# A change to a kernel

A Trainium2 kernel in Tile for eight cores. Each change is traced through the code before it is run; then its result is given, and at the end why.

## The inputs

From the reference program:

~~~python
kernel_name = 'mk_seq_preln_d1_jaxref_r2_0fa339'
~~~

The reference program's inputs, by name, type and shape, before any split over the cores:

~~~text
L0_attn_x: bfloat16 [2, 4096, 512]
L0_attn_ln_gamma: bfloat16 [512]
L0_attn_ln_beta: bfloat16 [512]
L0_attn_W_in: bfloat16 [2048, 512]
L0_attn_conv_w: bfloat16 [1024, 1, 4]
L0_attn_conv_b: bfloat16 [1024]
L0_attn_A_log: bfloat16 [1024, 16]
L0_attn_D_param: bfloat16 [1024]
L0_attn_W_xproj: bfloat16 [33, 1024]
L0_attn_W_dt: bfloat16 [1024, 33]
L0_attn_b_dt: bfloat16 [1024]
L0_attn_W_out: bfloat16 [512, 1024]
L0_ffn_cond: bfloat16 [4, 2048, 256]
L0_ffn_mask: bfloat16 [4, 2048]
L0_ffn_W_shared: bfloat16 [512, 512]
L0_ffn_W_expert: bfloat16 [512, 512]
L0_ffn_W_gate: bfloat16 [512, 7]
L0_ffn_bias: bfloat16 [512]
~~~

## The kernel

This version passes the check below.

~~~python
from concourse import mybir
import concourse.bass as bass
DT = mybir.dt
ALU = mybir.AluOpType
ACTF = mybir.ActivationFunctionType
AX = mybir.AxisListType
BF = DT.bfloat16
FP = DT.float32
T = 512
NCH = 8
NS = 16
EPS = 1e-5
CH4 = ("core_b", "hbm")
def input_shard_spec():
    return {
        "L0_attn_conv_w": (CH4, None, None),
        "L0_attn_conv_b": (CH4,),
        "L0_attn_A_log": (CH4, None),
        "L0_attn_D_param": (CH4,),
        "L0_attn_W_dt": (CH4, None),
        "L0_attn_b_dt": (CH4,),
        "L0_attn_W_xproj": (None, CH4),
        "L0_attn_W_out": (None, CH4),
    }
def kernel(tc, ins, outs):
    nc = tc.nc
    V, S, G, PE = nc.vector, nc.scalar, nc.gpsimd, nc.tensor
    x_in = ins["L0_attn_x"]
    out = outs[0]
    pid = nc.partition_id()
    b = pid // 4
    q = pid % 4
    xgd = [nc.dram_tensor(f"xgd{c}", [8, 128, 512], BF) for c in range(NCH)]
    cd = [nc.dram_tensor(f"cd{c}", [NS, T], BF) for c in range(NCH)]
    og = [nc.dram_tensor(f"og{c}", [8, 128, 512], BF) for c in range(NCH)]
    import contextlib
    with contextlib.ExitStack() as es:
        cp = es.enter_context(tc.tile_pool(name="const", bufs=1))
        pers = es.enter_context(tc.tile_pool(name="pers", bufs=1))
        wk = es.enter_context(tc.tile_pool(name="wk", bufs=2))
        sm = es.enter_context(tc.tile_pool(name="sm", bufs=4))
        ap_ = es.enter_context(tc.tile_pool(name="ap", bufs=4))
        gp = es.enter_context(tc.tile_pool(name="gp", bufs=3))
        psw = es.enter_context(tc.psum_pool(name="psw", bufs=3))
        psy = es.enter_context(tc.psum_pool(name="psy", bufs=2))
        psm = es.enter_context(tc.psum_pool(name="psm", bufs=3))
        rvd = [nc.dram_tensor(f"rvd{c}", [128, 8, 256], BF) for c in range(NCH - 1)]
        rlast = pers.tile([128, 8, 256], BF, name="rlast")
        recv = rvd + [rlast]
        g0 = [pers.tile([128, T], BF, name="g0B"), pers.tile([128, T], BF, name="g0C"), pers.tile([8, T], BF, name="g0D")]
        xpd = [nc.dram_tensor(f"xpd{c}", [8, 33, T], BF) for c in range(NCH)]
        idf = cp.tile([128, 128], FP, name="idf")
        ident = cp.tile([128, 128], BF, name="ident")
        G.memset(idf[:], 1.0)
        G.affine_select(out=idf[:], in_=idf[:], pattern=[[-1, 128]], compare_op=ALU.is_equal,
                        fill=0.0, base=0, channel_multiplier=1)
        V.tensor_copy(out=ident[:], in_=idf[:])
        dmat = cp.tile([128, 129], BF, name="dmat")
        V.memset(dmat[:], 0.0)
        V.tensor_copy(out=dmat[:, 1:129], in_=idf[:])
        V.tensor_sub(out=dmat[:, 0:128], in0=dmat[:, 0:128], in1=ident[:])
        drep = cp.tile([128, 129, NS], BF, name="drep")
        V.tensor_copy(out=drep[:], in_=dmat[:].unsqueeze(2).to_broadcast([128, 129, NS]))
        mhalf = cp.tile([128, 4], FP, name="mhalf")
        V.memset(mhalf[:], -0.5)
        ones1 = cp.tile([1, 128], BF, name="ones1")
        V.memset(ones1[:], 1.0)
        def load(shape, src, name, eng=None, dt=BF):
            t = cp.tile(shape, dt, name=name)
            (eng or nc.sync).dma_start(out=t[:], in_=src)
            return t
        def x_own_tile(t, tok):
            nc.sync.dma_start(out=t, in_=x_in[bass.ds(b, 1), tok, :].rearrange("o p f -> (o p) f"))
        def ln_tiles(xts):
            n = len(xts)
            mv = sm.tile([128, 4, 2], FP, name="mv")
            for i, xt in enumerate(xts):
                st = sm.tile([128, 6], FP, name="bst")
                V.bn_stats(out=st[:], in_=xt[:])
                V.bn_aggr(out=mv[:, i, :], in_=st[:])
            vv = sm.tile([128, 4], FP, name="vv")
            V.tensor_scalar(out=vv[:, 0:n], in0=mv[:, 0:n, 1], scalar1=1.0 + EPS, scalar2=EPS * EPS,
                            op0=ALU.mult, op1=ALU.add)
            rs = sm.tile([128, 4], FP, name="rs")
            G.tensor_tensor(out=rs[:, 0:n], in0=vv[:, 0:n], in1=mhalf[:, 0:n], op=ALU.pow)
            res = []
            for i, xt in enumerate(xts):
                xn = wk.tile([128, 512], BF, name="xn")
                V.tensor_scalar(out=xn[:], in0=xt[:], scalar1=mv[:, i, 0:1], scalar2=rs[:, i:i + 1],
                                op0=ALU.subtract, op1=ALU.mult)
                tp = psm.tile([128, 4, 128], BF, name="tp", tag="mm")
                for k in range(4):
                    PE.transpose(out=tp[:, k, :], in_=xn[:, k * 128:(k + 1) * 128], identity=ident[:])
                res.append(tp)
            return res
        x0 = [wk.tile([128, 512], BF, name="x0", tag="xt", bufs=4) for j in range(4)]
        for j in range(4):
            x_own_tile(x0[j][:], slice(j * 128, (j + 1) * 128))
        win = wk.tile([128, 4, 512], BF, name="win", tag="wnat", bufs=1)
        W_in = ins["L0_attn_W_in"]
        nc.scalar.dma_start(out=win[:, 0:2, :], in_=W_in[bass.ds(q * 256, 256), :].rearrange("(m p) k -> p m k", p=128))
        nc.scalar.dma_start(out=win[:, 2:4, :], in_=W_in[bass.ds(q * 256 + 1024, 256), :].rearrange("(m p) k -> p m k", p=128))
        gam = load([128, 4], ins["L0_attn_ln_gamma"][:].rearrange("(k p) -> p k", p=128), "gam")
        bet = load([128, 4], ins["L0_attn_ln_beta"][:].rearrange("(k p) -> p k", p=128), "bet")
        cw = load([128, 2, 4], ins["L0_attn_conv_w"][:].rearrange("(m p) o k -> p m (o k)", p=128), "cw")
        cb = load([128, 2], ins["L0_attn_conv_b"][:].rearrange("(m p) -> p m", p=128), "cb")
        al = load([128, 2, NS], ins["L0_attn_A_log"][:].rearrange("(m p) n -> p m n", p=128), "al")
        dp = load([128, 2], ins["L0_attn_D_param"][:].rearrange("(m p) -> p m", p=128), "dp")
        wdt = load([128, 2, 33], ins["L0_attn_W_dt"][:].rearrange("(m p) k -> p m k", p=128), "wdt")
        bdt = load([128, 2], ins["L0_attn_b_dt"][:].rearrange("(m p) -> p m", p=128), "bdt")
        wxp = load([33, 256], ins["L0_attn_W_xproj"][:], "wxp")
        wout = load([128, 4, 256], ins["L0_attn_W_out"][:].rearrange("(j p) d -> p j d", p=128), "wout")
        wg = load([128, 4, 7], ins["L0_ffn_W_gate"][:].rearrange("(k p) e -> p k e", p=128), "wg")
        fb = load([1, 512], ins["L0_ffn_bias"][:].rearrange("(o f) -> o f", o=1), "fb")
        def f32(src, shape, name):
            t = cp.tile(shape, FP, name=name)
            V.tensor_copy(out=t[:], in_=src)
            return t
        gamf = f32(gam[:], [128, 4], "gamf")
        cbf = f32(cb[:], [128, 2], "cbf")
        cwf = f32(cw[:], [128, 2, 4], "cwf")
        dpf = f32(dp[:], [128, 2], "dpf")
        bdtf = f32(bdt[:], [128, 2], "bdtf")
        A = cp.tile([128, 2, NS], FP, name="A")
        S.activation(A[:], al[:], ACTF.Exp)
        V.tensor_scalar(out=A[:], in0=A[:], scalar1=-1.0, scalar2=None, op0=ALU.mult)
        Ab = cp.tile([128, 2, NS], FP, name="Ab")
        V.tensor_scalar(out=Ab[:], in0=A[:], scalar1=0.001, scalar2=None, op0=ALU.mult)
        iA = cp.tile([128, 2, NS], FP, name="iA")
        V.tensor_scalar(out=iA[:], in0=A[:], scalar1=1e-8, scalar2=None, op0=ALU.add)
        V.reciprocal(out=iA[:], in_=iA[:])
        iAb = cp.tile([128, 2, NS], BF, name="iAb")
        V.tensor_copy(out=iAb[:], in_=iA[:])
        iAr = cp.tile([128, 2, NS], FP, name="iAr")
        V.tensor_copy(out=iAr[:], in_=iAb[:])
        wt = cp.tile([128, 4, 4, 128], BF, name="wt")
        biasx = cp.tile([128, 4], FP, name="biasx")
        bps = psm.tile([128, 4], FP, name="bps", tag="mm")
        for k in range(4):
            tp = psm.tile([128, 4, 128], BF, name="tp", tag="mm")
            for m in range(4):
                PE.transpose(out=tp[:, m, :], in_=win[:, m, k * 128:(k + 1) * 128], identity=ident[:])
            wraw = wk.tile([128, 4, 128], BF, name="wraw", bufs=1)
            S.copy(wraw[:], tp[:])
            V.tensor_scalar(out=wt[:, k, :, :], in0=wraw[:], scalar1=gamf[:, k:k + 1], scalar2=None, op0=ALU.mult)
            for m in range(4):
                PE.matmul(bps[:, m:m + 1], lhsT=wraw[:, m, :], rhs=bet[:, k:k + 1], start=(k == 0 and m == 0),
                          stop=(k == 3 and m == 3), skip_group_check=True)
        V.tensor_copy(out=biasx[:], in_=bps[:])
        cdg = cp.tile([128, 2, 4, 128], BF, name="cdg")
        idg = cp.tile([128, 2, NS, 128], BF, name="idg")
        for m in range(2):
            for k in range(4):
                V.tensor_scalar(out=cdg[:, m, k, :], in0=ident[:], scalar1=cwf[:, m, k:k + 1], scalar2=None, op0=ALU.mult)
        wxT = cp.tile([128, 2, 33], BF, name="wxT")
        tp = psm.tile([128, 2, 34], BF, name="tpx", tag="mm")
        for m in range(2):
            PE.transpose(out=tp[:, m, 0:33], in_=wxp[:, m * 128:(m + 1) * 128], identity=ident[0:33, 0:33])
        V.tensor_copy(out=wxT[:], in_=tp[:, :, 0:33])
        selF = cp.tile([128, NS], FP, name="selF")
        V.tensor_reduce(out=selF[:], in_=idf[:].rearrange("p (r n) -> p n r", n=NS), axis=AX.X, op=ALU.add)
        bp2 = cp.tile([128, 2], FP, name="bp2")
        V.tensor_reduce(out=bp2[:], in_=idf[:].rearrange("p (h r) -> p h r", h=2), axis=AX.X, op=ALU.add)
        b82 = cp.tile([8, 2], FP, name="b82")
        V.tensor_reduce(out=b82[:], in_=idf[0:8, 0:8].rearrange("p (h r) -> p h r", h=2), axis=AX.X, op=ALU.add)
        pm = cp.tile([128, 1], FP, name="pm")
        V.tensor_copy(out=pm[:], in_=bp2[:, bass.ds(b, 1)])
        pm8 = cp.tile([8, 1], FP, name="pm8")
        V.tensor_copy(out=pm8[:], in_=b82[:, bass.ds(b, 1)])
        sel = cp.tile([128, NS], BF, name="sel")
        V.tensor_scalar(out=sel[:], in0=selF[:], scalar1=pm[:, 0:1], scalar2=None, op0=ALU.mult)
        wdB = cp.tile([128, 2, 128], BF, name="wdB")
        wdC = cp.tile([128, 2, 128], BF, name="wdC")
        wd0 = cp.tile([8, 2, 128], BF, name="wd0")
        for m in range(2):
            for o, dst in ((1, wdB), (17, wdC)):
                rep = wk.tile([128, 8, NS], BF, name="rep", bufs=1)
                V.tensor_copy(out=rep[:], in_=wdt[:, m, o:o + NS].unsqueeze(1).to_broadcast([128, 8, NS]))
                tp = psm.tile([128, 128], BF, name="tpw", tag="mm")
                PE.transpose(out=tp[:], in_=rep[:].rearrange("p r n -> p (r n)"), identity=ident[:])
                V.tensor_scalar(out=dst[:, m, :], in0=tp[:], scalar1=pm[:, 0:1], scalar2=None, op0=ALU.mult)
            rep0 = wk.tile([128, 8], BF, name="rep0")
            V.tensor_copy(out=rep0[:], in_=wdt[:, m, 0:1].to_broadcast([128, 8]))
            tp = psm.tile([8, 128], BF, name="tpw0", tag="mm")
            PE.transpose(out=tp[:], in_=rep0[:], identity=ident[:])
            V.tensor_scalar(out=wd0[:, m, :], in0=tp[:], scalar1=pm8[:, 0:1], scalar2=None, op0=ALU.mult)
        iAT = cp.tile([NS, 2, 128], BF, name="iAT")
        for m in range(2):
            tp = psm.tile([NS, 128], BF, name="tpi", tag="mm")
            PE.transpose(out=tp[:], in_=iAb[:, m, :], identity=ident[:])
            V.tensor_copy(out=iAT[:, m, :], in_=tp[:])
        woT = cp.tile([128, 2, 512], BF, name="woT")
        wsT = cp.tile([128, 4, 512], BF, name="wsT")
        weT = cp.tile([128, 4, 512], BF, name="weT")
        carry = [cp.tile([128, NS], BF, name=f"carry{m}") for m in range(2)]
        def late_weights():
            for m in range(2):
                for n in range(NS):
                    G.tensor_scalar(out=idg[:, m, n, :], in0=ident[:], scalar1=iAr[:, m, n:n + 1], scalar2=0.0,
                                    op0=ALU.mult, op1=ALU.add)
        def ffn_weights():
            for m in range(2):
                tp = psm.tile([128, 4, 128], BF, name="tp", tag="mm")
                for j in range(4):
                    PE.transpose(out=tp[:, j, :], in_=wout[:, j, m * 128:(m + 1) * 128], identity=ident[:])
                S.copy(woT[:, m, :], tp[:].rearrange("p a b -> p (a b)"))
                yield
            for nm, dst in (("L0_ffn_W_shared", wsT), ("L0_ffn_W_expert", weT)):
                src = wk.tile([128, 4, 512], BF, name="wffn", tag="wnat", bufs=1)
                nc.sync.dma_start(out=src[:], in_=ins[nm][:].rearrange("(j p) k -> p j k", p=128))
                for k in range(4):
                    tp = psm.tile([128, 4, 128], BF, name="tp", tag="mm")
                    for j in range(4):
                        PE.transpose(out=tp[:, j, :], in_=src[:, j, k * 128:(k + 1) * 128], identity=ident[:])
                    S.copy(dst[:, k, :], tp[:].rearrange("p a b -> p (a b)"))
                    yield
        cc = es.enter_context(tc.collective(
            replica_groups=[list(range(8))],
            shared_outs=[t[:] for t in recv + g0 + xgd[1:] + xpd[1:] + og], sems=4 * NCH))
        sems = cc.sems
        st = [dict() for _ in range(NCH)]
        def fe0(c):
            d = st[c]
            xt = wk.tile([128, 512], BF, name="xt", tag="xt", bufs=4)
            nc.sync.dma_start(out=xt[:], in_=x_in[bass.ds(b, 1), bass.ds(q * 128 + c * T, 128), :].rearrange("o p f -> (o p) f"))
            yield
            (tp,) = ln_tiles([xt])
            snd = wk.tile([128, 512], BF, name="xsnd", bufs=1)
            S.copy(snd[:], tp[:].rearrange("p a b -> p (a b)"))
            yield
            n = cc.remote_dma_broadcast_einops(xgd[c][:], snd[:], remote_sem=sems[4 * c], repeat="R p f -> S R p f")
            cc.wait_inc(sems[4 * c], n, acquire=[xgd[c][:]])
            xnT = wk.tile([128, 4, 4, 128], BF, name="xnT", bufs=2)
            nc.sync.dma_start(out=xnT[:].rearrange("p j k t -> p j (k t)"),
                              in_=xgd[c][bass.ds(b * 4, 4)].rearrange("j p f -> p j f"))
            d["xnT"] = xnT
            yield
        def fe1(c):
            d = st[c]
            xnT = d["xnT"]
            xpre = wk.tile([128, 2, T + 3], BF, name="xpre", bufs=2)
            d["xpre"] = xpre
            if c == 0:
                V.memset(xpre[:, :, 0:3], 0.0)
            else:
                G.tensor_copy(out=xpre[:, :, 0:3], in_=st[c - 1]["xpre"][:, :, T:T + 3])
            for m in range(2):
                ps = psm.tile([128, T], FP, name="ps_in", tag="mm")
                for k in range(4):
                    PE.matmul(ps[:], lhsT=wt[:, k, m, :], rhs=xnT[:, :, k, :], start=(k == 0), stop=(k == 3))
                S.activation(xpre[:, m, 3:T + 3], ps[:], ACTF.Identity, bias=biasx[:, m:m + 1])
                yield
            xs = wk.tile([128, 2, T], BF, name="xs", bufs=3)
            zs = wk.tile([128, 2, T], BF, name="zs", bufs=3)
            d["xs"], d["zs"] = xs, zs
            for m in range(2):
                ps = psm.tile([128, T], FP, name="ps_cv", tag="mm")
                for k in range(4):
                    PE.matmul(ps[:], lhsT=cdg[:, m, k, :], rhs=xpre[:, m, k:k + T], start=(k == 0), stop=(k == 3))
                S.activation(xs[:, m, :], ps[:], ACTF.Silu, bias=cbf[:, m:m + 1])
            for m in range(2):
                ps = psm.tile([128, T], FP, name="ps_z", tag="mm")
                for k in range(4):
                    PE.matmul(ps[:], lhsT=wt[:, k, 2 + m, :], rhs=xnT[:, :, k, :], start=(k == 0), stop=(k == 3))
                S.activation(zs[:, m, :], ps[:], ACTF.Silu, bias=biasx[:, 2 + m:3 + m])
            yield
            ps = psm.tile([33, T], FP, name="ps_xp", tag="mm")
            for m in range(2):
                PE.matmul(ps[:], lhsT=wxT[:, m, :], rhs=xs[:, m, :], start=(m == 0), stop=(m == 1))
            xpb = wk.tile([33, T], BF, name="xpb", bufs=1)
            S.copy(xpb[:], ps[:])
            sem = sems[4 * c + 1]
            if c == 0:
                d["g"] = g0
                n = 0
                for t, lo, hi in ((g0[0], 1, 17), (g0[1], 17, 33), (g0[2], 0, 1)):
                    n += cc.remote_dma_broadcast_einops(t[:], xpb[lo:hi, :], remote_sem=sem, repeat="R p f -> S (R p) f")
                cc.wait_inc(sem, n, acquire=[t[:] for t in g0])
            else:
                n = cc.remote_dma_broadcast_einops(xpd[c][:], xpb[:], remote_sem=sem, repeat="R p f -> S R p f")
                cc.wait_inc(sem, n, acquire=[xpd[c][:]])
                gb = wk.tile([128, T], BF, name="gb")
                gc = wk.tile([128, T], BF, name="gc")
                gd = wk.tile([8, T], BF, name="gd")
                d["g"] = [gb, gc, gd]
                for r in range(8):
                    nc.sync.dma_start(out=gb[r * 16:r * 16 + 16, :], in_=xpd[c][r, 1:17, :])
                    nc.sync.dma_start(out=gc[r * 16:r * 16 + 16, :], in_=xpd[c][r, 17:33, :])
                nc.sync.dma_start(out=gd[:], in_=xpd[c][:, 0, :])
            yield
            tp = psm.tile([128, 4, 2, 128], BF, name="tp_xT", tag="mm")
            for i in range(4):
                for m in range(2):
                    PE.transpose(out=tp[:, i, m, :], in_=xs[:, m, i * 128:(i + 1) * 128], identity=ident[:])
            xT = wk.tile([128, 4, 2, 128], BF, name="xT", bufs=3)
            S.copy(xT[:], tp[:])
            d["xT"] = xT
            yield
        def fe2(c):
            d = st[c]
            gB, gC, gD = d["g"]
            psc = psm.tile([NS, T], FP, name="ps_c", tag="mm")
            PE.matmul(psc[:], lhsT=sel[:], rhs=gC[:], start=True, stop=True)
            crow = wk.tile([NS, T], BF, name="crow", bufs=1)
            S.copy(crow[:], psc[:])
            nc.sync.dma_start(out=cd[c][:], in_=crow[:])
            d["crow"] = crow
            yield
            dtt = wk.tile([128, 2, T], FP, name="dtt")
            d["dt"] = dtt
            for m in range(2):
                ps = psm.tile([128, T], FP, name="ps_dt", tag="mm")
                PE.matmul(ps[:], lhsT=wdB[:, m, :], rhs=gB[:], start=True, stop=False)
                PE.matmul(ps[:], lhsT=wdC[:, m, :], rhs=gC[:], start=False, stop=False)
                PE.matmul(ps[:], lhsT=wd0[:, m, :], rhs=gD[:], start=False, stop=True)
                S.activation(dtt[:, m, :], ps[:], ACTF.Softplus, bias=bdtf[:, m:m + 1])
            yield
            psb = psm.tile([128, 4, NS], FP, name="ps_bt", tag="mm")
            for i in range(4):
                PE.matmul(psb[:, i, :], lhsT=gB[:, i * 128:(i + 1) * 128], rhs=sel[:], start=True, stop=True,
                          skip_group_check=True)
            bT = wk.tile([128, 4, NS], BF, name="bT")
            V.tensor_copy(out=bT[:], in_=psb[:])
            bd = wk.tile([128, 4, 129, NS], BF, name="bd")
            d["bd"] = bd
            for i in range(4):
                V.tensor_tensor(out=bd[:, i], in0=drep[:], in1=bT[:, i, :].unsqueeze(1).to_broadcast([128, 129, NS]), op=ALU.mult)
                yield
            psb2 = psm.tile([NS, T], FP, name="ps_b", tag="mm")
            PE.matmul(psb2[:], lhsT=sel[:], rhs=gB[:], start=True, stop=True)
            cbp = wk.tile([NS, T], BF, name="cbp", bufs=1)
            V.tensor_tensor(out=cbp[:], in0=psb2[:], in1=crow[:], op=ALU.mult)
            xg = wk.tile([128, 2, T], BF, name="xg")
            d["xg"] = xg
            yield
            for m in range(2):
                ps = psm.tile([128, T], FP, name="ps_g", tag="mm")
                PE.matmul(ps[:], lhsT=iAT[:, m, :], rhs=cbp[:], start=True, stop=True)
                V.scalar_tensor_tensor(out=xg[:, m, :], in0=ps[:], scalar=dpf[:, m:m + 1], in1=d["xs"][:, m, :],
                                       op0=ALU.add, op1=ALU.mult)
                yield
        def load_cbc(c, ng):
            t = wk.tile([128, 4, T], BF, name="cbc", bufs=4)
            nc.sync.dma_start(out=t[:].rearrange("p n t -> p (n t)"),
                              in_=cd[c][ng * 4:ng * 4 + 4, :].rearrange("n t -> (n t)").partition_broadcast(128))
            st[c].setdefault("cbc", {})[ng] = t
        def scan(c, step):
            d = st[c]
            yz = wk.tile([128, 2, T], BF, name="yz")
            d["yz"] = yz
            for m in range(2):
                yp = psy.tile([128, T], FP, name="yp")
                for ng in range(4):
                    if m == 0 and c == 0:
                        load_cbc(c, ng)
                    if m == 1 and c + 1 < NCH:
                        pass
                    gt = gp.tile([128, 4, T], BF, name="gt")
                    for k in range(4):
                        n = ng * 4 + k
                        wp = psw.tile([128, T], FP, name="wp")
                        for i in range(4):
                            w = 129 if i < 3 else 128
                            PE.matmul(wp[:, i * 128:i * 128 + w], lhsT=d["xT"][:, i, m, :], rhs=d["bd"][:, i, 0:w, n],
                                      start=(i == 0), stop=(i == 3 and c == 0), skip_group_check=True)
                        if c > 0:
                            p = st[c - 1]
                            PE.matmul(wp[:, 0:1], lhsT=p["xT"][:, 3, m, :], rhs=p["bd"][:, 3, 128:129, n],
                                      start=False, stop=True, skip_group_check=True)
                        a = ap_.tile([128, T], FP, name="a")
                        S.activation(a[:], d["dt"][:, m, :], ACTF.Exp, scale=A[:, m, n:n + 1], bias=Ab[:, m, n:n + 1])
                        V.tensor_tensor_scan(out=gt[:, k, :], data0=wp[:], data1=a[:],
                                             initial=(0.0 if c == 0 else carry[m][:, n:n + 1]), op0=ALU.add, op1=ALU.mult)
                        step()
                    if c < NCH - 1:
                        G.tensor_copy(out=carry[m][:, ng * 4:ng * 4 + 4], in_=gt[:, :, T - 1])
                    cg = gp.tile([128, 4, T], BF, name="cg", bufs=2)
                    G.tensor_tensor(out=cg[:], in0=gt[:], in1=d["cbc"][ng][:], op=ALU.mult)
                    for k in range(4):
                        n = ng * 4 + k
                        PE.matmul(yp[:], lhsT=idg[:, m, n, :], rhs=cg[:, k, :], start=(n == 0), stop=False)
                PE.matmul(yp[:], lhsT=ident[:], rhs=d["xg"][:, m, :], start=False, stop=True)
                V.tensor_tensor(out=yz[:, m, :], in0=yp[:], in1=d["zs"][:, m, :], op=ALU.mult)
            if c + 1 < NCH:
                for ng in range(4):
                    load_cbc(c + 1, ng)
        def be1(c):
            d = st[c]
            snd = wk.tile([128, 8, 4, 64], BF, name="snd", bufs=1)
            for j in range(4):
                ps = psm.tile([128, T], FP, name="ps_o", tag="mm")
                for m in range(2):
                    PE.matmul(ps[:], lhsT=woT[:, m, j * 128:(j + 1) * 128], rhs=d["yz"][:, m, :], start=(m == 0), stop=(m == 1))
                S.copy(snd[:, :, j, :], ps[:].rearrange("p (s t) -> p s t", s=8))
                yield
            n = cc.remote_dma_broadcast_einops(recv[c][:], snd[:].rearrange("p s j t -> p s (j t)"), remote_sem=sems[4 * c + 2],
                                               rearrange="R p S f -> S p R f")
            cc.wait_inc(sems[4 * c + 2], n, acquire=[recv[c][:]])
            yield
        def be2(c):
            xr = wk.tile([128, 512], BF, name="xr", bufs=1)
            for h in range(2):
                nc.sync.dma_start(out=xr[h * 64:(h + 1) * 64, :], in_=x_in[h, bass.ds(pid * 64 + c * T, 64), :])
            yield
            ps = psm.tile([128, 512], FP, name="ps_x2", tag="mm")
            PE.matmul(ps[:], lhsT=ident[:], rhs=xr[:], start=True, stop=False, skip_group_check=True)
            if c < NCH - 1:
                rt = wk.tile([128, 8, 256], BF, name="rt", bufs=1)
                nc.sync.dma_start(out=rt[:], in_=recv[c][:])
            else:
                rt = rlast
            rv = rt[:].rearrange("p r (j t) -> p r j t", j=4)
            for h in range(2):
                for r in range(4):
                    for j in range(4):
                        PE.matmul(ps[h * 64:(h + 1) * 64, j * 128:(j + 1) * 128], lhsT=rv[:, h * 4 + r, j, :], rhs=ident[:],
                                  start=False, stop=(h == 1 and r == 3 and j == 3), skip_group_check=True)
            x2 = wk.tile([128, 512], BF, name="x2")
            s1 = sm.tile([128, 1], FP, name="s1")
            S.activation(x2[:], ps[:], ACTF.Identity, accum_out=s1[:])
            nmu = sm.tile([128, 1], FP, name="nmu")
            G.tensor_scalar(out=nmu[:], in0=s1[:], scalar1=-1.0 / 512, scalar2=0.0, op0=ALU.mult, op1=ALU.add)
            jk = wk.tile([128, 512], BF, name="jk", bufs=1)
            s2 = sm.tile([128, 1], FP, name="s2")
            S.activation(jk[:], ps[:], ACTF.Square, bias=nmu[:], accum_out=s2[:])
            vv = sm.tile([128, 1], FP, name="vv2")
            G.tensor_scalar(out=vv[:], in0=s2[:], scalar1=1.0 / 512, scalar2=EPS, op0=ALU.mult, op1=ALU.add)
            rs = sm.tile([128, 1], FP, name="rs2")
            G.tensor_tensor(out=rs[:], in0=vv[:], in1=mhalf[:, 0:1], op=ALU.pow)
            nb = sm.tile([128, 1], FP, name="nb")
            G.tensor_tensor(out=nb[:], in0=rs[:], in1=nmu[:], op=ALU.mult)
            yield
            xf = wk.tile([128, 512], BF, name="xf", bufs=1)
            S.activation(xf[:], ps[:], ACTF.Identity, bias=nb[:], scale=rs[:])
            tp = psm.tile([128, 4, 128], BF, name="tp", tag="mm")
            for k in range(4):
                PE.transpose(out=tp[:, k, :], in_=xf[:, k * 128:(k + 1) * 128], identity=ident[:])
            xfT = wk.tile([128, 4, 128], BF, name="xfT", bufs=1)
            S.copy(xfT[:], tp[:])
            yield
            pg = psm.tile([128, 7], FP, name="ps_gate", tag="mm")
            for k in range(4):
                PE.matmul(pg[:], lhsT=xfT[:, k, :], rhs=wg[:, k, :], start=(k == 0), stop=(k == 3))
            lg = sm.tile([128, 8], FP, name="lg")
            V.memset(lg[:, 7:8], -3.0e38)
            V.tensor_copy(out=lg[:, 0:7], in_=pg[:])
            m8 = sm.tile([128, 8], FP, name="m8")
            V.max(out=m8[:], in_=lg[:])
            nm = sm.tile([128, 1], FP, name="nm")
            V.tensor_scalar(out=nm[:], in0=m8[:, 0:1], scalar1=-1.0, scalar2=None, op0=ALU.mult)
            e2 = sm.tile([128, 2], FP, name="e2")
            S.activation(e2[:], m8[:, 0:2], ACTF.Exp, bias=nm[:])
            den = sm.tile([128, 1], FP, name="den")
            V.tensor_add(out=den[:], in0=e2[:, 0:1], in1=e2[:, 1:2])
            V.reciprocal(out=den[:], in_=den[:])
            ew = sm.tile([128, 2], FP, name="ew")
            V.tensor_scalar(out=ew[:], in0=e2[:], scalar1=den[:, 0:1], scalar2=None, op0=ALU.mult)
            wsum = sm.tile([128, 1], FP, name="wsum")
            V.tensor_add(out=wsum[:], in0=ew[:, 0:1], in1=ew[:, 1:2])
            yield
            p1 = psm.tile([128, 512], FP, name="ps_sh", tag="mm")
            for k in range(4):
                PE.matmul(p1[:], lhsT=xfT[:, k, :], rhs=wsT[:, k, :], start=(k == 0), stop=False)
            PE.matmul(p1[:], lhsT=ones1[:], rhs=fb[:], start=False, stop=False)
            PE.matmul(p1[:], lhsT=ident[:], rhs=x2[:], start=False, stop=True)
            sh = wk.tile([128, 512], FP, name="sh", bufs=1)
            S.copy(sh[:], p1[:])
            p2 = psm.tile([128, 512], FP, name="ps_ex", tag="mm")
            for k in range(4):
                PE.matmul(p2[:], lhsT=xfT[:, k, :], rhs=weT[:, k, :], start=(k == 0), stop=(k == 3))
            ot = wk.tile([128, 512], BF, name="ot")
            V.scalar_tensor_tensor(out=ot[:], in0=p2[:], scalar=wsum[:, 0:1], in1=sh[:], op0=ALU.mult, op1=ALU.add)
            yield
            n = cc.remote_dma_broadcast_einops(og[c][:], ot[:], remote_sem=sems[4 * c + 3], repeat="R p f -> S R p f")
            cc.wait_inc(sems[4 * c + 3], n, acquire=[og[c][:]])
            for h in range(2):
                nc.sync.dma_start(out=out[h, c * T:(c + 1) * T, :].rearrange("(r p) f -> r p f", r=8),
                                  in_=og[c][:, h * 64:(h + 1) * 64, :])
            yield
        def run(g):
            for _ in g:
                pass
        tps = ln_tiles(x0)
        xnT0 = wk.tile([128, 4, 4, 128], BF, name="xnT", bufs=2)
        for j in range(4):
            S.copy(xnT0[:, j], tps[j][:])
        st[0]["xnT"] = xnT0
        run(fe1(0))
        late_weights()
        run(fe0(1))
        run(fe2(0))
        run(fe1(1))
        run(fe0(2))
        for c in range(NCH):
            bg = []
            if c == 0:
                bg.append(ffn_weights())
            if c > 0:
                bg.append(be1(c - 1))
            if c + 1 < NCH:
                bg.append(fe2(c + 1))
            if c + 2 < NCH:
                bg.append(fe1(c + 2))
            if c > 0:
                bg.append(be2(c - 1))
            if c + 3 < NCH:
                bg.append(fe0(c + 3))
            def step():
                while bg:
                    try:
                        next(bg[0])
                        return
                    except StopIteration:
                        bg.pop(0)
            scan(c, step)
            while bg:
                step()
        run(be1(NCH - 1))
        run(be2(NCH - 1))
~~~

## The check

Each version is built for the chip and then run in the instruction-level simulator with its race detector on. The run must end, and the outputs must be finite and agree with the reference within bounds. A version can fail by a data race, a semaphore race, a deadlock, NaN or inf, wrong values, a read of memory that it has not written, or a refusal by the build. The simulator fills memory that was never written with NaN and refuses most reads of bytes that still belong to an earlier tile. Tile gives a tile its slot at its first write; tiles of one tag take their slots in the order in which the code first writes them, while other ready work may be reordered; a deadlock over slots is found when the kernel is built. The race detector takes semaphore waits and drains, with what follows from them, as order. Queue order serves between TensorE's matmuls and transposes, except in the row-tile case below; on another engine it does not order a compute instruction's write after an earlier compute instruction's read, whatever the distance. It also counts as data races, when nothing orders them, two engines on one PSUM bank and 32-partition quadrant, reads included; two matmuls from different row tiles of one tiling mode into one bank and quadrant; and two Pool instructions in which different Q7 cores both read or both write the same 16 partitions, the cores being counted from each operand's start partition. A wait on an engine's compute instruction covers its earlier compute instructions. Most reads of SBUF or PSUM bytes last written under another tensor's name are refused, padding included.

## Change 1, to the kernel above

~~~diff
--- before.py
+++ after.py
@@ -39,14 +39,13 @@
         pers = es.enter_context(tc.tile_pool(name="pers", bufs=1))
         wk = es.enter_context(tc.tile_pool(name="wk", bufs=2))
         sm = es.enter_context(tc.tile_pool(name="sm", bufs=4))
-        ap_ = es.enter_context(tc.tile_pool(name="ap", bufs=4))
+        ap_ = es.enter_context(tc.tile_pool(name="ap", bufs=7))
         gp = es.enter_context(tc.tile_pool(name="gp", bufs=3))
         psw = es.enter_context(tc.psum_pool(name="psw", bufs=3))
         psy = es.enter_context(tc.psum_pool(name="psy", bufs=2))
         psm = es.enter_context(tc.psum_pool(name="psm", bufs=3))
-        rvd = [nc.dram_tensor(f"rvd{c}", [128, 8, 256], BF) for c in range(NCH - 1)]
-        rlast = pers.tile([128, 8, 256], BF, name="rlast")
-        recv = rvd + [rlast]
+        rvd = [nc.dram_tensor(f"rvd{c}", [128, 8, 256], BF) for c in range(NCH)]
+        recv = rvd
         g0 = [pers.tile([128, T], BF, name="g0B"), pers.tile([128, T], BF, name="g0C"), pers.tile([8, T], BF, name="g0D")]
         xpd = [nc.dram_tensor(f"xpd{c}", [8, 33, T], BF) for c in range(NCH)]
         idf = cp.tile([128, 128], FP, name="idf")
@@ -196,8 +195,7 @@
         def late_weights():
             for m in range(2):
                 for n in range(NS):
-                    G.tensor_scalar(out=idg[:, m, n, :], in0=ident[:], scalar1=iAr[:, m, n:n + 1], scalar2=0.0,
-                                    op0=ALU.mult, op1=ALU.add)
+                    V.tensor_scalar(out=idg[:, m, n, :], in0=ident[:], scalar1=iAr[:, m, n:n + 1], scalar2=None, op0=ALU.mult)
         def ffn_weights():
             for m in range(2):
                 tp = psm.tile([128, 4, 128], BF, name="tp", tag="mm")
@@ -225,9 +223,9 @@
             nc.sync.dma_start(out=xt[:], in_=x_in[bass.ds(b, 1), bass.ds(q * 128 + c * T, 128), :].rearrange("o p f -> (o p) f"))
             yield
             (tp,) = ln_tiles([xt])
+            yield
             snd = wk.tile([128, 512], BF, name="xsnd", bufs=1)
             S.copy(snd[:], tp[:].rearrange("p a b -> p (a b)"))
-            yield
             n = cc.remote_dma_broadcast_einops(xgd[c][:], snd[:], remote_sem=sems[4 * c], repeat="R p f -> S R p f")
             cc.wait_inc(sems[4 * c], n, acquire=[xgd[c][:]])
             xnT = wk.tile([128, 4, 4, 128], BF, name="xnT", bufs=2)
@@ -235,7 +233,7 @@
                               in_=xgd[c][bass.ds(b * 4, 4)].rearrange("j p f -> p j f"))
             d["xnT"] = xnT
             yield
-        def fe1(c):
+        def in_proj_x(c):
             d = st[c]
             xnT = d["xnT"]
             xpre = wk.tile([128, 2, T + 3], BF, name="xpre", bufs=2)
@@ -243,30 +241,76 @@
             if c == 0:
                 V.memset(xpre[:, :, 0:3], 0.0)
             else:
-                G.tensor_copy(out=xpre[:, :, 0:3], in_=st[c - 1]["xpre"][:, :, T:T + 3])
+                S.copy(xpre[:, :, 0:3], st[c - 1]["xpre"][:, :, T:T + 3])
             for m in range(2):
                 ps = psm.tile([128, T], FP, name="ps_in", tag="mm")
                 for k in range(4):
                     PE.matmul(ps[:], lhsT=wt[:, k, m, :], rhs=xnT[:, :, k, :], start=(k == 0), stop=(k == 3))
+                yield
                 S.activation(xpre[:, m, 3:T + 3], ps[:], ACTF.Identity, bias=biasx[:, m:m + 1])
-                yield
-            xs = wk.tile([128, 2, T], BF, name="xs", bufs=3)
-            zs = wk.tile([128, 2, T], BF, name="zs", bufs=3)
-            d["xs"], d["zs"] = xs, zs
-            for m in range(2):
-                ps = psm.tile([128, T], FP, name="ps_cv", tag="mm")
-                for k in range(4):
-                    PE.matmul(ps[:], lhsT=cdg[:, m, k, :], rhs=xpre[:, m, k:k + T], start=(k == 0), stop=(k == 3))
-                S.activation(xs[:, m, :], ps[:], ACTF.Silu, bias=cbf[:, m:m + 1])
-            for m in range(2):
-                ps = psm.tile([128, T], FP, name="ps_z", tag="mm")
-                for k in range(4):
-                    PE.matmul(ps[:], lhsT=wt[:, k, 2 + m, :], rhs=xnT[:, :, k, :], start=(k == 0), stop=(k == 3))
-                S.activation(zs[:, m, :], ps[:], ACTF.Silu, bias=biasx[:, 2 + m:3 + m])
-            yield
+            yield
+        def act_group(c1, c2):
+            jobs = []
+            if c1 is not None:
+                d1 = st[c1]
+                dtt = wk.tile([128, 2, T], FP, name="dtt")
+                d1["dt"] = dtt
+                gB, gC, gD = d1["g"]
+                def mk_dt(m):
+                    def pe():
+                        ps = psm.tile([128, T], FP, name="ps_dt", tag="mm")
+                        PE.matmul(ps[:], lhsT=wdB[:, m, :], rhs=gB[:], start=True, stop=False)
+                        PE.matmul(ps[:], lhsT=wdC[:, m, :], rhs=gC[:], start=False, stop=False)
+                        PE.matmul(ps[:], lhsT=wd0[:, m, :], rhs=gD[:], start=False, stop=True)
+                        return ps
+                    def act(ps):
+                        S.activation(dtt[:, m, :], ps[:], ACTF.Softplus, bias=bdtf[:, m:m + 1])
+                        V.tensor_scalar(out=dtt[:, m, :], in0=dtt[:, m, :], scalar1=0.001, scalar2=None, op0=ALU.add)
+                    return pe, act
+                jobs += [mk_dt(0), mk_dt(1)]
+            if c2 is not None:
+                d2 = st[c2]
+                xs = wk.tile([128, 2, T], BF, name="xs", bufs=3)
+                zs = wk.tile([128, 2, T], BF, name="zs", bufs=4)
+                d2["xs"], d2["zs"] = xs, zs
+                def mk_cv(m):
+                    def pe():
+                        ps = psm.tile([128, T], FP, name="ps_cv", tag="mm")
+                        for k in range(4):
+                            PE.matmul(ps[:], lhsT=cdg[:, m, k, :], rhs=d2["xpre"][:, m, k:k + T], start=(k == 0), stop=(k == 3))
+                        return ps
+                    def act(ps):
+                        S.activation(xs[:, m, :], ps[:], ACTF.Silu, bias=cbf[:, m:m + 1])
+                    return pe, act
+                def mk_z(m):
+                    def pe():
+                        ps = psm.tile([128, T], FP, name="ps_z", tag="mm")
+                        for k in range(4):
+                            PE.matmul(ps[:], lhsT=wt[:, k, 2 + m, :], rhs=d2["xnT"][:, :, k, :], start=(k == 0), stop=(k == 3))
+                        return ps
+                    def act(ps):
+                        S.activation(zs[:, m, :], ps[:], ACTF.Silu, bias=biasx[:, 2 + m:3 + m])
+                    return pe, act
+                jobs += [mk_cv(0), mk_cv(1), mk_z(0), mk_z(1)]
+            fl = []
+            na = 0
+            for i, (pe, act) in enumerate(jobs):
+                fl.append(pe())
+                if len(fl) - na == 3:
+                    jobs[na][1](fl[na])
+                    na += 1
+                yield "hold" if na else None
+            while na < len(jobs):
+                jobs[na][1](fl[na])
+                na += 1
+            yield
+        def xproj(c):
+            d = st[c]
+            xs = d["xs"]
             ps = psm.tile([33, T], FP, name="ps_xp", tag="mm")
             for m in range(2):
                 PE.matmul(ps[:], lhsT=wxT[:, m, :], rhs=xs[:, m, :], start=(m == 0), stop=(m == 1))
+            yield
             xpb = wk.tile([33, T], BF, name="xpb", bufs=1)
             S.copy(xpb[:], ps[:])
             sem = sems[4 * c + 1]
@@ -292,6 +336,7 @@
             for i in range(4):
                 for m in range(2):
                     PE.transpose(out=tp[:, i, m, :], in_=xs[:, m, i * 128:(i + 1) * 128], identity=ident[:])
+            yield
             xT = wk.tile([128, 4, 2, 128], BF, name="xT", bufs=3)
             S.copy(xT[:], tp[:])
             d["xT"] = xT
@@ -301,33 +346,27 @@
             gB, gC, gD = d["g"]
             psc = psm.tile([NS, T], FP, name="ps_c", tag="mm")
             PE.matmul(psc[:], lhsT=sel[:], rhs=gC[:], start=True, stop=True)
-            crow = wk.tile([NS, T], BF, name="crow", bufs=1)
-            S.copy(crow[:], psc[:])
-            nc.sync.dma_start(out=cd[c][:], in_=crow[:])
-            d["crow"] = crow
-            yield
-            dtt = wk.tile([128, 2, T], FP, name="dtt")
-            d["dt"] = dtt
-            for m in range(2):
-                ps = psm.tile([128, T], FP, name="ps_dt", tag="mm")
-                PE.matmul(ps[:], lhsT=wdB[:, m, :], rhs=gB[:], start=True, stop=False)
-                PE.matmul(ps[:], lhsT=wdC[:, m, :], rhs=gC[:], start=False, stop=False)
-                PE.matmul(ps[:], lhsT=wd0[:, m, :], rhs=gD[:], start=False, stop=True)
-                S.activation(dtt[:, m, :], ps[:], ACTF.Softplus, bias=bdtf[:, m:m + 1])
-            yield
             psb = psm.tile([128, 4, NS], FP, name="ps_bt", tag="mm")
             for i in range(4):
                 PE.matmul(psb[:, i, :], lhsT=gB[:, i * 128:(i + 1) * 128], rhs=sel[:], start=True, stop=True,
                           skip_group_check=True)
+            yield
+            crow = wk.tile([NS, T], BF, name="crow", bufs=1)
+            S.copy(crow[:], psc[:])
+            nc.sync.dma_start(out=cd[c][:], in_=crow[:])
             bT = wk.tile([128, 4, NS], BF, name="bT")
             V.tensor_copy(out=bT[:], in_=psb[:])
+            psb2 = psm.tile([NS, T], FP, name="ps_b", tag="mm")
+            PE.matmul(psb2[:], lhsT=sel[:], rhs=gB[:], start=True, stop=True)
+            yield
+            bl = wk.tile([128, NS], BF, name="bl", bufs=3)
+            V.tensor_tensor(out=bl[:], in0=drep[:, 128, :], in1=bT[:, 3, :], op=ALU.mult)
+            d["bl"] = bl
             bd = wk.tile([128, 4, 129, NS], BF, name="bd")
             d["bd"] = bd
             for i in range(4):
                 V.tensor_tensor(out=bd[:, i], in0=drep[:], in1=bT[:, i, :].unsqueeze(1).to_broadcast([128, 129, NS]), op=ALU.mult)
                 yield
-            psb2 = psm.tile([NS, T], FP, name="ps_b", tag="mm")
-            PE.matmul(psb2[:], lhsT=sel[:], rhs=gB[:], start=True, stop=True)
             cbp = wk.tile([NS, T], BF, name="cbp", bufs=1)
             V.tensor_tensor(out=cbp[:], in0=psb2[:], in1=crow[:], op=ALU.mult)
             xg = wk.tile([128, 2, T], BF, name="xg")
@@ -336,54 +375,67 @@
             for m in range(2):
                 ps = psm.tile([128, T], FP, name="ps_g", tag="mm")
                 PE.matmul(ps[:], lhsT=iAT[:, m, :], rhs=cbp[:], start=True, stop=True)
+                yield
                 V.scalar_tensor_tensor(out=xg[:, m, :], in0=ps[:], scalar=dpf[:, m:m + 1], in1=d["xs"][:, m, :],
                                        op0=ALU.add, op1=ALU.mult)
-                yield
         def load_cbc(c, ng):
-            t = wk.tile([128, 4, T], BF, name="cbc", bufs=4)
+            t = wk.tile([128, 4, T], BF, name="cbc", bufs=3)
             nc.sync.dma_start(out=t[:].rearrange("p n t -> p (n t)"),
                               in_=cd[c][ng * 4:ng * 4 + 4, :].rearrange("n t -> (n t)").partition_broadcast(128))
             st[c].setdefault("cbc", {})[ng] = t
-        def scan(c, step):
-            d = st[c]
-            yz = wk.tile([128, 2, T], BF, name="yz")
-            d["yz"] = yz
-            for m in range(2):
-                yp = psy.tile([128, T], FP, name="yp")
-                for ng in range(4):
-                    if m == 0 and c == 0:
-                        load_cbc(c, ng)
-                    if m == 1 and c + 1 < NCH:
-                        pass
-                    gt = gp.tile([128, 4, T], BF, name="gt")
-                    for k in range(4):
-                        n = ng * 4 + k
-                        wp = psw.tile([128, T], FP, name="wp")
-                        for i in range(4):
-                            w = 129 if i < 3 else 128
-                            PE.matmul(wp[:, i * 128:i * 128 + w], lhsT=d["xT"][:, i, m, :], rhs=d["bd"][:, i, 0:w, n],
-                                      start=(i == 0), stop=(i == 3 and c == 0), skip_group_check=True)
-                        if c > 0:
-                            p = st[c - 1]
-                            PE.matmul(wp[:, 0:1], lhsT=p["xT"][:, 3, m, :], rhs=p["bd"][:, 3, 128:129, n],
-                                      start=False, stop=True, skip_group_check=True)
-                        a = ap_.tile([128, T], FP, name="a")
-                        S.activation(a[:], d["dt"][:, m, :], ACTF.Exp, scale=A[:, m, n:n + 1], bias=Ab[:, m, n:n + 1])
-                        V.tensor_tensor_scan(out=gt[:, k, :], data0=wp[:], data1=a[:],
-                                             initial=(0.0 if c == 0 else carry[m][:, n:n + 1]), op0=ALU.add, op1=ALU.mult)
-                        step()
-                    if c < NCH - 1:
-                        G.tensor_copy(out=carry[m][:, ng * 4:ng * 4 + 4], in_=gt[:, :, T - 1])
-                    cg = gp.tile([128, 4, T], BF, name="cg", bufs=2)
-                    G.tensor_tensor(out=cg[:], in0=gt[:], in1=d["cbc"][ng][:], op=ALU.mult)
-                    for k in range(4):
-                        n = ng * 4 + k
-                        PE.matmul(yp[:], lhsT=idg[:, m, n, :], rhs=cg[:, k, :], start=(n == 0), stop=False)
+        SL = [(c, ng, m, k) for c in range(NCH) for ng in range(4) for m in range(2) for k in range(4)]
+        NSL = len(SL)
+        LA, LW, LAG = 6, 2, 8
+        at, wps, gts, cgs = {}, {}, {}, {}
+        def emit_a(s):
+            c, ng, m, k = SL[s]
+            n = ng * 4 + k
+            a = ap_.tile([128, T], FP, name="a")
+            S.activation(a[:], st[c]["dt"][:, m, :], ACTF.Exp, scale=A[:, m, n:n + 1])
+            at[s] = a
+        def emit_w(s):
+            c, ng, m, k = SL[s]
+            n = ng * 4 + k
+            d = st[c]
+            wp = psw.tile([128, T], FP, name="wp")
+            for i in range(4):
+                w = 129 if i < 3 else 128
+                PE.matmul(wp[:, i * 128:i * 128 + w], lhsT=d["xT"][:, i, m, :], rhs=d["bd"][:, i, 0:w, n],
+                          start=(i == 0), stop=(i == 3 and c == 0), skip_group_check=True)
+            if c > 0:
+                p = st[c - 1]
+                PE.matmul(wp[:, 0:1], lhsT=p["xT"][:, 3, m, :], rhs=p["bl"][:, n:n + 1],
+                          start=False, stop=True, skip_group_check=True)
+            wps[s] = wp
+        def emit_scan(s):
+            c, ng, m, k = SL[s]
+            n = ng * 4 + k
+            g = s // 4
+            if k == 0:
+                gts[g] = gp.tile([128, 4, T], BF, name="gt")
+            gt = gts[g]
+            V.tensor_tensor_scan(out=gt[:, k, :], data0=wps.pop(s)[:], data1=at.pop(s)[:],
+                                 initial=(0.0 if c == 0 else carry[m][:, n:n + 1]), op0=ALU.add, op1=ALU.mult)
+            if k == 3:
+                if c < NCH - 1:
+                    G.tensor_copy(out=carry[m][:, ng * 4:ng * 4 + 4], in_=gt[:, :, T - 1])
+                cg = gp.tile([128, 4, T], BF, name="cg", bufs=2)
+                G.tensor_tensor(out=cg[:], in0=gt[:], in1=st[c]["cbc"][ng][:], op=ALU.mult)
+                cgs[g] = cg
+                del gts[g]
+        def emit_y(s):
+            c, ng, m, k = SL[s]
+            n = ng * 4 + k
+            d = st[c]
+            if n == 0:
+                d[("yp", m)] = psy.tile([128, T], FP, name=f"yp{m}", bufs=1)
+                if m == 0:
+                    d["yz"] = wk.tile([128, 2, T], BF, name="yz")
+            yp = d[("yp", m)]
+            PE.matmul(yp[:], lhsT=idg[:, m, n, :], rhs=cgs[s // 4][:, k, :], start=(n == 0), stop=False)
+            if n == NS - 1:
                 PE.matmul(yp[:], lhsT=ident[:], rhs=d["xg"][:, m, :], start=False, stop=True)
-                V.tensor_tensor(out=yz[:, m, :], in0=yp[:], in1=d["zs"][:, m, :], op=ALU.mult)
-            if c + 1 < NCH:
-                for ng in range(4):
-                    load_cbc(c + 1, ng)
+                V.tensor_tensor(out=d["yz"][:, m, :], in0=yp[:], in1=d["zs"][:, m, :], op=ALU.mult)
         def be1(c):
             d = st[c]
             snd = wk.tile([128, 8, 4, 64], BF, name="snd", bufs=1)
@@ -404,11 +456,8 @@
             yield
             ps = psm.tile([128, 512], FP, name="ps_x2", tag="mm")
             PE.matmul(ps[:], lhsT=ident[:], rhs=xr[:], start=True, stop=False, skip_group_check=True)
-            if c < NCH - 1:
-                rt = wk.tile([128, 8, 256], BF, name="rt", bufs=1)
-                nc.sync.dma_start(out=rt[:], in_=recv[c][:])
-            else:
-                rt = rlast
+            rt = wk.tile([128, 8, 256], BF, name="rt", bufs=1)
+            nc.sync.dma_start(out=rt[:], in_=recv[c][:])
             rv = rt[:].rearrange("p r (j t) -> p r j t", j=4)
             for h in range(2):
                 for r in range(4):
@@ -480,40 +529,70 @@
         def run(g):
             for _ in g:
                 pass
+        es.enter_context(tc.manual_schedule(engines={mybir.EngineType.PE, mybir.EngineType.Activation,
+                                                     mybir.EngineType.DVE, mybir.EngineType.Pool}))
         tps = ln_tiles(x0)
         xnT0 = wk.tile([128, 4, 4, 128], BF, name="xnT", bufs=2)
         for j in range(4):
             S.copy(xnT0[:, j], tps[j][:])
         st[0]["xnT"] = xnT0
-        run(fe1(0))
+        run(in_proj_x(0))
+        run(act_group(None, 0))
+        run(xproj(0))
         late_weights()
         run(fe0(1))
         run(fe2(0))
-        run(fe1(1))
+        for ng in range(3):
+            load_cbc(0, ng)
+        run(in_proj_x(1))
+        run(act_group(0, 1))
+        run(xproj(1))
         run(fe0(2))
+        def chain(*gs):
+            for g in gs:
+                if g is not None:
+                    yield from g
+        next_a = next_w = 0
         for c in range(NCH):
-            bg = []
-            if c == 0:
-                bg.append(ffn_weights())
-            if c > 0:
-                bg.append(be1(c - 1))
-            if c + 1 < NCH:
-                bg.append(fe2(c + 1))
-            if c + 2 < NCH:
-                bg.append(fe1(c + 2))
-            if c > 0:
-                bg.append(be2(c - 1))
-            if c + 3 < NCH:
-                bg.append(fe0(c + 3))
-            def step():
-                while bg:
-                    try:
-                        next(bg[0])
-                        return
-                    except StopIteration:
-                        bg.pop(0)
-            scan(c, step)
-            while bg:
-                step()
+            p1 = c + 1 < NCH
+            p2 = c + 2 < NCH
+            bg = chain(ffn_weights() if c == 0 else None,
+                       fe2(c + 1) if p1 else None,
+                       in_proj_x(c + 2) if p2 else None,
+                       be1(c - 1) if c > 0 else None,
+                       act_group(c + 1 if p1 else None, c + 2 if p2 else None) if p1 else None,
+                       xproj(c + 2) if p2 else None,
+                       be2(c - 1) if c > 0 else None,
+                       fe0(c + 3) if c + 3 < NCH else None)
+            hold = False
+            done = False
+            for j in range(32):
+                s = c * 32 + j
+                while next_w < NSL and next_w <= s + LW and (next_w // 32 == c or j >= 32 - LW):
+                    emit_w(next_w)
+                    next_w += 1
+                if not hold or next_a <= s:
+                    while next_a < NSL and next_a <= s + LA:
+                        emit_a(next_a)
+                        next_a += 1
+                for _ in range(2 if j % 2 else 1):
+                    if not done:
+                        try:
+                            hold = next(bg) == "hold"
+                        except StopIteration:
+                            done = True
+                            hold = False
+                emit_scan(s)
+                if j % 8 == 7:
+                    nxt = c * 4 + j // 8 + 3
+                    if nxt < NCH * 4:
+                        load_cbc(nxt // 4, nxt % 4)
+                if s >= LAG:
+                    emit_y(s - LAG)
+            if not done:
+                print("bg left over", c)
+                run(bg)
+        for s in range(NSL - LAG, NSL):
+            emit_y(s)
         run(be1(NCH - 1))
         run(be2(NCH - 1))
~~~

### Trace

1. Hunks in order.
 - `ap_` bufs 4 to 7; the `rlast` tile becomes an eighth DRAM `rvd`.
 - `late_weights` moves from Pool to Vector.
 - `fe0` and `fe1` yields move; `fe1` splits into `in_proj_x`, `act_group`, `xproj`; `zs` bufs 3 to 4; 0.001 is added into `dtt`.
 - `fe2` loses the dt work and gains `bl` (bufs 3).
 - `cbc` bufs 4 to 3.
 - `scan` becomes `emit_a`, `emit_w`, `emit_scan`, `emit_y` over slots ordered (c, ng, m, k), with yp0/yp1 at one buffer each.
 - `be2` always loads `rt`.
 - `tc.manual_schedule` covers PE, Activation, DVE and Pool; a new main loop drives `chain`.

2. Space. `a` adds 3 × 2048 B and `zs` adds 2048 B; `rlast` gives back 4096 B and `cbc` 4096 B. The net is 0 plus three 32-byte `bl` tiles and any padding. PSUM stays at 3 + 2 + 3 = 8 banks. Closed.

3. Values. `Ab` was A·0.001 as bias; now A·(dt + 0.001) is formed by the in-place Vector add. This is the same quantity. `bl` is `drep[:, 128, :]` times `bT[:, 3, :]`, the same as column 128 of `bd[:, 3]`. `late_weights` keeps the product. Closed.

4. Steady-state rings. At step s, `emit_w` reaches s+2, so `psw` (3) needs scan(s-1), already emitted. `emit_a` reaches s+6, so `ap_` (7) needs scan(s-1) as well. cg of group g, at s = 4g+3, needs y(4g-5), emitted in the same step on PE just afterwards. PE does not need that cg before it, so there is no cycle. `cbc` for group i+3 follows the last multiply of group i. These rings hold.

5. Background count. Step j takes 1 next when even and 2 when odd: 3 by j=1, 6 by j=3, 9 by j=5, 10 by j=6, 12 by j=7, 27 by j=17, 48 by j=31. Yields: `ffn_weights` 10, `fe2` 9 (1, 1, 4, 1, 2), `in_proj_x` 3, `be1` 5, `act_group` 7, `xproj` 4, `be2` 6, `fe0` 3. At c = 1 the total is 37, which fits. Both dt halves are emitted at next 26 for c = 0 (j=17) and next 21 for c = 1, before `emit_a` crosses the chunk at j=26. The crow store precedes the load at j=15. Closed.

6. PSUM "mm" with 3 buffers: `act_group` drains the oldest once three are open; `fe2` holds psc and psb, then psb2, then ps_g. `ln_tiles(x0)` writes four tp tiles before any copy, but the copies sit on Activation and depend only on their own transposes. No cycle there.

7. With four engines under `manual_schedule`, does any slot wait point to work further down the same queue? The name and the added look-ahead indicate that each listed engine keeps written order; the builder's code is not printed. Take `xT`, bufs=3, at c = 1. `xproj(3)` runs `S.copy(xT[:], tp[:])`. Nexts before `xproj`: 9+3+5+7 = 24; the copy is in next 28, at j=18. It is the fourth `xT`, so its slot is that of `xT` of chunk 0.

8. Who still reads `xT(0)`? `emit_w` in chunk 1 issues `PE.matmul(wp[:, 0:1], lhsT=p["xT"][:, 3, m, :], rhs=p["bl"][:, n:n + 1]` with p = st[0], for every slot of the chunk. The last is s = 63, emitted at j=29. `bl` was split off `bd` for this overhang, while `xT` keeps three buffers for four live chunks (0, 1, 2, 3).

9. Follow the wait. The Activation copy at j=18 waits for PE's emit_w(63). That wp needs the slot of scan(60), which needs a(60). At j=18 `next_a` has gone no further than s+6 = 50+6 = 56, so a(60) is emitted at j=22, behind the waiting copy on Activation. The ring is copy, emit_w(63), scan(60), a(60), copy. Nothing inside it can move.

10. A second ring comes earlier. `xg` has 2 buffers. At c = 1, `fe2(2)` first writes `xg(2)` by `V.scalar_tensor_tensor` in next 9, at j=5, and needs `xg(0)` free. `emit_y` reads `xg(0)` for m=1 at n=15, slot 31, which with LAG 8 is emitted at s=39, j=7. PE first reaches emit_w(40) at j=6, whose wp needs scan(37). scan(37) is emitted at j=5 after the background call, so it lies behind the stalled Vector instruction. This ring also closes on itself.

11. Were the order not kept, would the rest hold? `be1(c-1)` reads `yz` after `emit_y` at j=7 only when 12 yields precede it (c = 1 to 5). At c = 6 `in_proj_x` is absent, so `be1(5)` starts in next 10 at j=6, while `yz[:, 1, :]` is written at j=7. At c = 7 `be1(6)` starts at j=0, with `yz(6)` first written at j=3. So these reads are placed before their writers: a read of unwritten or earlier-tile bytes.

12. Other rings: `bd` (2) frees at j=29 of the previous chunk; `dtt` (2), `xs` (3), `xpre` (2) and `zs` (4) have their last readers earlier in order. rt and rvd[7] are ordered through `cc.wait_inc` with `acquire`. The shift of `idg` to Vector adds no conflict.

13. Weighing. The Trainium skill's PSUM page states that ScalarE and VectorE queues are strict FIFO; with the written order kept under `tc.manual_schedule`, an instruction waiting for a slot blocks all that is written behind it on its engine. Two slot cycles arise in chunk 1, and slot cycles are found while the kernel is built, before any simulated read. The misplaced `yz` reads at chunks 6 and 7 would come later, in simulation, unless the builder objects to them while tracing. The forecast is a deadlock over slots at build, with the unwritten read as second.

Verdict before the run: it deadlocks (chance of passing: 3 in 100).

### Result

The version deadlocked.

~~~text
concourse.bass_interp.DeadlockException: Deadlock detected!
Tile cbc_1335 (needed by I-1336, InstDMACopy from kernel.py::383) is waiting for a slot of tag 'cbc' (without tag= or offset=, a tile's tag is its name) of pool 'wk' (bufs=3); all of that tag's slots are held by cbc_1115, cbc_1199, cbc_944.
Tile xg_1279 (needed by I-1293, InstTensorScalarPtr from kernel.py::379) is waiting for a slot of tag 'xg' (without tag= or offset=, a tile's tag is its name) of pool 'wk' (bufs=2); all of that tag's slots are held by xg_520, xg_867.
Tile a_1304 (needed by I-1305, InstActivation from kernel.py::394) is waiting for a slot of tag 'a' (without tag= or offset=, a tile's tag is its name) of pool 'ap' (bufs=7); all of that tag's slots are held by a_1193, a_1208, a_1226, a_1247, a_1258, a_1275, a_1289.
Tile wp_1298 (needed by I-1299, InstMatmult from kernel.py::403) is waiting for a slot of tag 'wp' (without tag= or offset=, a tile's tag is its name) of pool 'psw' (bufs=3); all of that tag's slots are held by wp_1252, wp_1269, wp_1283.
If the tiles on a line above must be live at the same time, raise bufs= for their tag or give some of them another tag.
Core 0, ins I-1296, InstTensorScalarPtr from kernel.py::417 deadlocked waiting for instruction I-1293, InstTensorScalarPtr from kernel.py::379 to start in instruction I-1296
Core 0, ins I-1300, InstMatmult from kernel.py::403 deadlocked waiting for instruction I-1299, InstMatmult from kernel.py::403 to start in instruction I-1300
Core 0, ins I-1301, InstMatmult from kernel.py::403 deadlocked waiting for instruction I-1300, InstMatmult from kernel.py::403 to start in instruction I-1301
Core 0, ins I-1303, InstMatmult from kernel.py::407 deadlocked waiting for instruction I-1299, InstMatmult from kernel.py::403 to start in instruction I-1303
Core 0, ins I-1303, InstMatmult from kernel.py::407 deadlocked waiting for instruction I-1301, InstMatmult from kernel.py::403 to start in instruction I-1303
[cut]
~~~

## Trying a fix

Step 10 found it: `xg_1279`, needed by I-1293, waits on `xg_520` and `xg_867`; scan I-1296, `wp_1298` and `a_1304` stall behind. Steps 9 and 11 show `xT` and early `be1` likewise. A third `xg`, fourth `xT` and a gate are needed, with `rt` reusing `wnat` to pay 4096 bytes.

~~~diff
--- before.py
+++ after.py
@@ -338,5 +338,5 @@
                     PE.transpose(out=tp[:, i, m, :], in_=xs[:, m, i * 128:(i + 1) * 128], identity=ident[:])
             yield
-            xT = wk.tile([128, 4, 2, 128], BF, name="xT", bufs=3)
+            xT = wk.tile([128, 4, 2, 128], BF, name="xT", bufs=4)
             S.copy(xT[:], tp[:])
             d["xT"] = xT
@@ -370,5 +370,5 @@
             cbp = wk.tile([NS, T], BF, name="cbp", bufs=1)
             V.tensor_tensor(out=cbp[:], in0=psb2[:], in1=crow[:], op=ALU.mult)
-            xg = wk.tile([128, 2, T], BF, name="xg")
+            xg = wk.tile([128, 2, T], BF, name="xg", bufs=3)
             d["xg"] = xg
             yield
@@ -437,6 +437,9 @@
                 PE.matmul(yp[:], lhsT=ident[:], rhs=d["xg"][:, m, :], start=False, stop=True)
                 V.tensor_tensor(out=d["yz"][:, m, :], in0=yp[:], in1=d["zs"][:, m, :], op=ALU.mult)
+                d["yz_done"] = m == 1
         def be1(c):
             d = st[c]
+            while not d.get("yz_done"):
+                yield
             snd = wk.tile([128, 8, 4, 64], BF, name="snd", bufs=1)
             for j in range(4):
@@ -457,5 +460,5 @@
             ps = psm.tile([128, 512], FP, name="ps_x2", tag="mm")
             PE.matmul(ps[:], lhsT=ident[:], rhs=xr[:], start=True, stop=False, skip_group_check=True)
-            rt = wk.tile([128, 8, 256], BF, name="rt", bufs=1)
+            rt = wk.tile([128, 8, 256], BF, name="rt", tag="wnat", bufs=1)
             nc.sync.dma_start(out=rt[:], in_=recv[c][:])
             rv = rt[:].rearrange("p r (j t) -> p r j t", j=4)
~~~

Each new `xg` and `xT` now takes a slot whose readers were emitted in the chunk before. `be1(5)` and `be1(6)` start at j=8, after `yz` is whole; chunks 1 to 5 keep their counts, and chunk 6 needs 26 nexts. SBUF stays at about 212576 bytes per partition, close to the limit of about 208 KiB. `wnat` is idle once `ffn_weights` ends in chunk 0. An unseen ring or race in later chunks is the remaining risk. Chance of passing: 80 in 100.

The patched version passed the check.

The pass confirms that the slot ring is gone and that the whole patch satisfies the check; the patched version was not run on a chip. It cures the fault and keeps the change. The `xT` buffer and the `be1` gate were not tested alone, so neither is proven necessary. What it gives up is slack: `rt` now shares `wnat`, and `be1(5)` and `be1(6)` start later. `Ab` is still computed, though nothing reads it.

## Why change 1 failed

The deciding rule is in the message: an instruction waits for an earlier one on its engine to start. The message does not name `tc.manual_schedule`, but that is what the change adds for these engines. In the passing kernel, `scan(c)` issued both of its reads of `d["xg"]` by the end of its chunk, before `fe2(c + 2)` wrote the next tile of that slot, and there was no `manual_schedule`.

On a chip. The build stops while the instructions are being ordered, so no program exists and nothing reaches a chip.

The trace in hindsight. The forecast before the run was right, and step 10 decided it; its numbers recount. Step 7's written-order premise was inferred from the name and the added look-ahead, and the message bears it out. The `xT` ring of steps 7 to 9 recounts correctly too, but was never met by itself, as the `xg` ring comes earlier. Step 11's early `yz` reads at chunks 6 and 7 were likewise not reached. The patched version removes both, so its pass does not show what either would have done alone.

To carry over. When a change fixes each engine's order by hand and delays a tile's last reader by a lag, place every new first write of that tag against that reader in step numbers, and follow whether the reader's engine needs something queued behind the write.
